# A change to a kernel

A Trainium2 kernel in raw Bass. Each change is traced through the code before it is run; then its result is given, and at the end why.

## The inputs

From the reference program:

~~~python
kernel_name = 'mk_seq_postln_d1_jaxref_r8_ac1e08'
~~~

The reference program's inputs, by name, type and shape:

~~~text
L0_attn_x: float32 [16, 256, 128]
L0_attn_in_w: float32 [128, 256]
L0_attn_in_b: float32 [256]
L0_attn_conv_w: float32 [256, 1, 4]
L0_attn_conv_b: float32 [256]
L0_attn_A_log: float32 [16]
L0_attn_B_mat: float32 [16, 256]
L0_attn_C_mat: float32 [16, 256]
L0_attn_D_vec: float32 [256]
L0_attn_gate_w: float32 [128, 256]
L0_attn_gate_b: float32 [256]
L0_attn_dt1_w: float32 [256, 16]
L0_attn_dt1_b: float32 [16]
L0_attn_dt2_w: float32 [16, 256]
L0_attn_dt2_b: float32 [256]
L0_attn_out_w: float32 [256, 128]
L0_attn_out_b: float32 [128]
L0_ffn_wqkv: float32 [2, 128, 1536]
L0_ffn_q_scale: float32 [2, 64]
L0_ffn_k_scale: float32 [2, 64]
L0_ffn_wo: float32 [2, 512, 128]
L0_ffn_ln_g: float32 [2, 128]
L0_ffn_ln_b: float32 [2, 128]
L0_ffn_w1: float32 [2, 128, 682]
L0_ffn_b1: float32 [2, 682]
L0_ffn_w2: float32 [2, 341, 128]
L0_ffn_b2: float32 [2, 128]
~~~

## The kernel

This version passes the check below. Parts that the changes do not touch are left out, as marked.

~~~python
from contextlib import ExitStack
import concourse.bass as bass
from concourse import mybir
F32 = mybir.dt.float32
BF16 = mybir.dt.bfloat16
ALU = mybir.AluOpType
ACT = mybir.ActivationFunctionType
AX = mybir.AxisListType
P = 128
D = 128
DI = 256
HALF = DI // P
NST = 16
RANK = 16
TAPS = 4
BATCH, SEQ = 16, 256
SEQS = 2
GROUPS = BATCH // SEQS
TOK = SEQS * SEQ
TILES = TOK // P
SEQP = SEQ + 1
LAYERS, HEADS, DH, WIN = 2, 8, 64, 64
INNER = HEADS * DH
PAIRS = HEADS // 2
HID = int(D * 4 * 2 / 3)
CH = [(0, 128), (128, 128), (256, HID - 256)]
NCH = len(CH)
QK_SCALE = 8.0
EPS = 1e-5
A_RING = 3
R_RING = 3
MASKED = -3.0e38
PV = {}
PV_COLS = 0
for _name, _n in (("in_b", HALF), ("gate_b", HALF), ("conv_b", HALF), ("conv_w", HALF * TAPS),
                  ("D", HALF), ("dt1_b", 1), ("dt2_b", HALF), ("B", HALF * NST), ("C", HALF * NST),
                  ("ln_g", LAYERS), ("ln_b", LAYERS), ("b1a", LAYERS * NCH), ("b1g", LAYERS * NCH)):
    PV[_name] = PV_COLS
    PV_COLS += _n
BV = {}
BV_COLS = 0
for _name, _n in (("A_log", NST), ("out_b", D), ("qk_scale", LAYERS * 2 * DH), ("b2", LAYERS * D)):
    BV[_name] = BV_COLS
    BV_COLS += _n
def build(nc, t, out):
    with ExitStack() as ctx:
        def sb(name, shape, dt=F32):
            return ctx.enter_context(nc.sbuf_tensor(name, shape, dt))
        class Signal:
            def __init__(self, name, per=1):
                self.sem = ctx.enter_context(nc.semaphore(name))
                self.per = per
        def need(eng, signal, g, n=None):
            eng.wait_ge(signal.sem, g * signal.per + (signal.per if n is None else n))
        def did(ins, signal):
            ins.then_inc(signal.sem, 1)
        in_w = sb("in_w", [P, DI])
        gate_w = sb("gate_w", [P, DI])
# ... lines 59 to 73 left out
        rope_s = sb("rope_s", [P, LAYERS, 2, 2, DH])
        diag = sb("diag", [P, HALF, NST + 1, P])
        negA = sb("negA", [P, NST])
        rA = sb("rA", [P, NST])
        wsum = sb("wsum", [P, HALF, NST + 1])
        half_cw = sb("half_cw", [P, HALF * TAPS])
        half_cb = sb("half_cb", [P, HALF])
        half_gb = sb("half_gb", [P, HALF])
# ... lines 82 to 87 left out
        hu = sb("hu", [P, HALF * SEQS, SEQ])
        th = sb("th", [P, HALF * SEQS, SEQ])
        gate = sb("gate", [P, HALF * SEQS, SEQ])
        u = sb("u", [P, HALF * SEQS, SEQP])
        du = sb("du", [P, HALF * SEQS, SEQP])
        delta = sb("delta", [P, HALF * SEQS, SEQ])
        dt1_s = sb("dt1_s", [RANK, TOK])
        decay = sb("decay", [P, A_RING, HALF * SEQS, SEQP])
        scan = sb("scan", [P, R_RING, HALF * SEQS, SEQP])
# ... lines 97 to 102 left out
        x1c = sb("x1c", [P, TILES, D])
# ... lines 104 to 130 left out
        Y = [ctx.enter_context(nc.psum_tensor(f"Y{i}", [P, TOK], F32)) for i in range(HALF)]
        M = ctx.enter_context(nc.psum_tensor("M", [P, TOK], F32))
        F = [ctx.enter_context(nc.psum_tensor(f"F{i}", [P, TOK], F32)) for i in range(5)]
        w_in = ctx.enter_context(nc.semaphore("weights_in"))
        out_done = ctx.enter_context(nc.semaphore("out_done"))
        xT_in = ctx.enter_context(nc.semaphore("xT_in"))
        xres_in = ctx.enter_context(nc.semaphore("xres_in"))
# ... lines 138 to 151 left out
        du_sb = Signal("du_sb")
# ... lines 153 to 159 left out
        delta_sb = Signal("delta_sb")
        decay_sb = Signal("decay_sb", NST)
        scan_sb = Signal("scan_sb", NST)
        scan_used = Signal("scan_used", NST - 1)
        y_ps = Signal("y_ps", HALF)
        yg_sb = Signal("yg_sb", HALF)
        mo_ps = Signal("mo_ps")
        xb_sb = Signal("xb_sb")
        m_sum = Signal("m_sum")
# ... lines 169 to 173 left out
        x1_taken = Signal("x1_taken", 2)
        TS = LAYERS * TILES
# ... lines 176 to 207 left out
        f_rstd = Signal("f_rstd", LAYERS + 1)
# ... lines 209 to 219 left out
        def col(name, i=0, rows=P):
            return pv[0:rows, PV[name] + i:PV[name] + i + 1]
        def seqs(ap):
            return ap.rearrange("p (s l) -> p s l", s=SEQS)
        W_IN = [0]
        block = ctx.enter_context(nc.Block())
        @block.sync
        def _(sp):
            loads = [(in_w[:, :], t["in_w"]), (gate_w[:, :], t["gate_w"]),
# ... lines 229 to 243 left out
            for dst, src in loads:
                sp.dma_start(dst, src).then_inc(w_in, 16)
            W_IN[0] = 16 * len(loads)
            def load_x(g):
                sp.dma_start(xT[:, :], t["xT"][g]).then_inc(xT_in, 16)
                sp.dma_start(xres[:, :, :], t["x"][g].rearrange("(t p) d -> p t d", p=P)).then_inc(xres_in, 16)
            load_x(0)
            with sp.Fori(1, GROUPS) as g:
                sp.wait_ge(g_ps.sem, g * g_ps.per)
                sp.wait_ge(x1_sb.sem, g)
                load_x(g)
                sp.wait_ge(out_sb.sem, g)
                sp.dma_start(out[g - 1].rearrange("(t p) d -> p t d", p=P), outb[:, :, :]).then_inc(out_done, 16)
            need(sp, out_sb, GROUPS - 1)
            sp.dma_start(out[GROUPS - 1].rearrange("(t p) d -> p t d", p=P), outb[:, :, :]).then_inc(out_done, 16)
            sp.wait_ge(out_done, 16 * GROUPS)
        @block.gpsimd
        def _(pool):
            pool.memset(expo[:, :], -0.5).then_inc(expo_ready.sem, 1)
            pool.wait_ge(expo_ready.sem, 1)
            pool.wait_ge(zeros_ready.sem, 1)
            pool.wait_ge(w_in, W_IN[0])
            def bias(g):
                pool.wait_ge(xres_in, g * 16 + 16)
                did(pool.tensor_tensor(xres[:, :, :], xres[:, :, :],
                                       bv[:, BV["out_b"]:BV["out_b"] + D].unsqueeze(1).to_broadcast((P, TILES, D)),
                                       ALU.add), xb_sb)
            def rstd(dst, ve, done):
                did(pool.tensor_tensor(dst[:, :], ve[:, :], expo[:, 0:TILES], ALU.pow), done)
            def mamba_norm(g):
                need(pool, m_var, g)
                rstd(m_rs, m_ve, m_rstd)
            def take_x1(g):
                need(pool, x1_sb, g)
                for dst in (xf, x1c):
                    did(pool.tensor_tensor(dst[:, :, :], x1[:, :, :],
                                           zero[:, :].unsqueeze(1).to_broadcast((P, TILES, D)), ALU.add), x1_taken)
            def rope(g, l, i):
                n = l * TILES + i
                need(pool, ssc_sb, g, n + 1)
# ... lines 284 to 303 left out
                did(pool.tensor_tensor(flat, flat, rn[:, :].unsqueeze(2).to_broadcast((P, 2 * HEADS, DH)),
                                       ALU.mult), qk_sb)
            def ffn_norm(g, l):
                need(pool, f_var, g, l + 1)
                rstd(f_rs, f_ve, f_rstd)
            def ffn_bias(g, l):
                need(pool, x2_sb, g, l + 1)
                if l == 0:
                    pool.wait_ge(out_done, g * 16)
                did(pool.tensor_tensor(outb[:, :, :], xf[:, :, :],
                                       bv[:, BV["b2"] + l * D:BV["b2"] + (l + 1) * D].unsqueeze(1)
                                       .to_broadcast((P, TILES, D)), ALU.add), xb2_sb)
            with pool.Fori(0, GROUPS) as g:
                bias(g)
                mamba_norm(g)
                take_x1(g)
                for l in range(LAYERS):
                    for i in range(TILES):
                        rope(g, l, i)
                    ffn_bias(g, l)
                    ffn_norm(g, l)
                ffn_norm(g, LAYERS)
        @block.scalar
        def _(act):
            act.wait_ge(w_in, W_IN[0])
            act.activation(negA[:, :], bv[:, BV["A_log"]:BV["A_log"] + NST], ACT.Exp).then_inc(a_exp.sem, 1)
            act.wait_ge(setup_done.sem, 1)
            act.wait_ge(zeros_ready.sem, 1)
            def mamba_in(g):
                for h in range(HALF):
                    need(act, u_ps, g, h + 1)
                    did(act.activation(upre[:, h * SEQS:(h + 1) * SEQS, TAPS - 1:], seqs(Y[h][:, :]),
                                       ACT.Identity, bias=col("in_b", h)), upre_sb)
                for h in range(HALF):
                    need(act, g_ps, g, h + 1)
                    did(act.activation(gate[:, h * SEQS:(h + 1) * SEQS, :], seqs((M, Y[0])[h][:, :]),
                                       ACT.Identity, bias=half_gb[:, h:h + 1], scale=0.5), gh_sb)
                need(act, gh_sb, g)
                need(act, conv, g)
                did(act.activation(th[:, :, :], hu[:, :, :], ACT.Tanh), th_u)
                need(act, u_sb, g)
                did(act.activation(th[:, :, :], gate[:, :, :], ACT.Tanh), th_g)
            def mamba_dt(g):
                need(act, d1_ps, g)
                did(act.activation(dt1_s[:, :], M[0:RANK, :], ACT.Identity, bias=col("dt1_b", 0, RANK)), d1_sb)
                need(act, gate_sb, g)
                for h in range(HALF):
                    need(act, z_ps, g, h + 1)
                    did(act.activation(th[:, h * SEQS:(h + 1) * SEQS, :], seqs((Y[1], M)[h][:, :]),
                                       ACT.Abs, bias=col("dt2_b", h)), za_sb)
                need(act, za_sb, g)
                did(act.activation(th[:, :, :], th[:, :, :], ACT.Exp, scale=-1.0), e_sb)
                need(act, e_sb, g)
                did(act.activation(th[:, :, :], th[:, :, :], ACT.Ln, bias=1.0), l_sb)
            def mamba_decay(g, n):
                if n == 0:
                    need(act, delta_sb, g)
                if n >= A_RING:
                    need(act, scan_sb, g, n - A_RING + 1)
                did(act.activation(decay[:, n % A_RING, :, 1:], delta[:, :, :], ACT.Exp,
                                   scale=negA[:, n:n + 1]), decay_sb)
            def layer_in(g, l):
                need(act, ht_ps, g, l + 1)
                act.activation(hT[0:D // 2, :, :], seqs(F[2][0:D // 2, :]), ACT.Copy)
                did(act.activation(hT[D // 2:D, :, 1:], seqs(F[2][D // 2:D, :])[:, :, 0:SEQ - 1], ACT.Copy), ht_sb)
            def squares(g, l, i):
                n = l * TILES + i
                if n:
                    need(act, ss_sb, g, n)
                for a in range(2):
                    need(act, qkv_ps, g, 3 * n + a + 1)
                    did(act.activation(sq[:, a, :], F[a][:, :], ACT.Square), sq_sb)
                need(act, qkv_ps, g, 3 * n + 3)
                if l > 0:
                    need(act, o_ps, g, n - TILES + 1)
                    need(act, ve_sb, g, TILES + TILES // 2)
                did(act.activation(v_odd[:, i, :], F[2][:, :], ACT.Copy), v_sb)
            def probs_T(g, l, i):
                n = l * TILES + i
                need(act, pT_ps, g, 2 * n + 2)
                if n:
                    need(act, o_ps, g, n)
                did(act.activation(probT[:, 1::2, :], F[4][:, :].rearrange("p (h x) -> p h x", x=P), ACT.Copy), pTo_sb)
            def qk_T(g, l, i):
                n = l * TILES + i
                s, j = i // 2, i % 2
                if n >= 2:
                    need(act, s_ps, g, 2 * n - 2)
                need(act, qkT_ps, g, 2 * n + 1)
                did(act.activation(qT[:, i % 2], F[3][:, :].rearrange("p (c x) -> p c x", x=P), ACT.Copy), qkT_sb)
                need(act, qkT_ps, g, 2 * n + 2)
                did(act.activation(kT[:, s, :, WIN + j * P:WIN + (j + 1) * P],
                                   F[4][:, :].rearrange("p (c x) -> p c x", x=P), ACT.Copy), qkT_sb)
            def softmax(g, l, i):
                n = l * TILES + i
                if n:
                    need(act, pT_ps, g, 2 * n)
                if n >= 2:
                    need(act, rden_sb, g, n - 1)
                for a in range(2):
                    need(act, nmax_sb, g, 2 * n + a + 1)
                    for c in range(PAIRS):
                        h = 2 * c + a
                        ins = act.activation(prob[:, h, :], F[3 + a][:, c * P:(c + 1) * P], ACT.Exp,
                                             bias=nmax[:, i % 2, h:h + 1], accum_out=den[:, i % 2, h:h + 1])
                    did(ins, prob_sb)
            def out_T(g, l, i):
                n = l * TILES + i
                need(act, oT_ps, g, n + 1)
                if l > 0:
                    need(act, wo_ps, g, l)
                did(act.activation(oT[:, i], F[2][:, :].rearrange("p (c x) -> p c x", x=P), ACT.Copy), oT_sb)
            def norm_T(g, l):
                need(act, hnT_ps, g, l + 1)
                did(act.activation(hnT[:, :], F[1][:, :], ACT.Identity, bias=col("ln_b", l),
                                   scale=col("ln_g", l)), hnT_sb)
            def gelus(g, l):
                if l > 0:
                    need(act, w2_ps, g, l)
                for c, (_, n) in enumerate(CH):
                    k = l * NCH + c
                    need(act, up_ps, g, 2 * k + 1)
                    did(act.activation(hid[0:n, c, :], F[(3, 0, 2)[c]][0:n, :], ACT.Gelu,
                                       bias=col("b1g", l * NCH + c, n)), gelu_sb)
            with act.Fori(0, GROUPS) as g:
                mamba_in(g)
                mamba_dt(g)
                for n in range(NST):
                    mamba_decay(g, n)
                for l in range(LAYERS):
                    layer_in(g, l)
                    for s in range(TILES + 2):
                        if s < TILES:
                            squares(g, l, s)
                        if 0 <= s - 2:
                            probs_T(g, l, s - 2)
                        if 0 <= s - 1 < TILES:
                            qk_T(g, l, s - 1)
                            softmax(g, l, s - 1)
                        if 0 <= s - 2:
                            out_T(g, l, s - 2)
                    norm_T(g, l)
                    gelus(g, l)
        @block.vector
        def _(dve):
            def once(ins, count=[0]):
                count[0] += 1
                ins.then_inc(setup.sem, 1)
                dve.wait_ge(setup.sem, count[0])
            dve.memset(zero[:, :], 0.0)
            dve.memset(u[:, :, 0:1], 0.0)
# ... lines 455 to 458 left out
            dve.memset(kT[:, :, :, 0:WIN], 0.0)
            dve.memset(v_even[:, :, :], 0.0).then_inc(zeros_ready.sem, 1)
            dve.wait_ge(w_in, W_IN[0])
            dve.wait_ge(zeros_ready.sem, 1)
            dve.wait_ge(a_exp.sem, 1)
            once(dve.tensor_scalar(negA[:, :], negA[:, :], -1.0, None, ALU.mult))
            once(dve.reciprocal(rA[:, :], negA[:, :]))
            w = wsum[:, :, 0:NST]
            once(dve.tensor_tensor(w, pv[:, PV["B"]:PV["B"] + HALF * NST].rearrange("p (h n) -> p h n", h=HALF),
                                   pv[:, PV["C"]:PV["C"] + HALF * NST].rearrange("p (h n) -> p h n", h=HALF), ALU.mult))
            once(dve.tensor_tensor(w, w, rA[:, :].unsqueeze(1).to_broadcast((P, HALF, NST)), ALU.mult))
            once(dve.tensor_reduce(wsum[:, :, NST], w, AX.X, ALU.add))
            once(dve.tensor_tensor(wsum[:, :, NST], pv[:, PV["D"]:PV["D"] + HALF], wsum[:, :, NST], ALU.subtract))
            for h in range(HALF):
                for n in range(NST + 1):
                    ins = dve.tensor_scalar(diag[:, h, n, :], ident[:, :], wsum[:, h, n:n + 1], None, ALU.mult)
            once(ins)
            once(dve.tensor_scalar(half_cw[:, :], pv[:, PV["conv_w"]:PV["conv_w"] + HALF * TAPS], 0.5, None, ALU.mult))
            once(dve.tensor_scalar(half_cb[:, :], pv[:, PV["conv_b"]:PV["conv_b"] + HALF], 0.5, None, ALU.mult))
            once(dve.tensor_scalar(half_gb[:, :], pv[:, PV["gate_b"]:PV["gate_b"] + HALF], 0.5, None, ALU.mult))
            for l in range(LAYERS):
                for j in range(2):
# ... lines 481 to 483 left out
                    for b in range(2):
                        lo, hi = b * DH // 2, (b + 1) * DH // 2
                        other = slice((1 - b) * DH // 2, (2 - b) * DH // 2)
                        once(dve.tensor_tensor(rope_s[:, l, j, :, lo:hi], rope_s[:, l, j, :, lo:hi],
                                               sc[:, :, other], ALU.mult))
            dve.engine_nop().then_inc(setup_done.sem, 1)
            def convolve(g):
                for h in range(HALF):
                    ab = slice(h * SEQS, (h + 1) * SEQS)
                    need(dve, upre_sb, g, h + 1)
                    k = h * TAPS
                    did(dve.tensor_scalar(hu[:, ab, :], upre[:, ab, 0:SEQ], half_cw[:, k:k + 1], half_cb[:, h:h + 1],
                                          ALU.mult, ALU.add), conv)
                    for c in range(1, TAPS):
                        need(dve, conv, g, k + c)
                        did(dve.scalar_tensor_tensor(out=hu[:, ab, :], in0=upre[:, ab, c:c + SEQ],
                                                     scalar=half_cw[:, k + c:k + c + 1], in1=hu[:, ab, :],
                                                     op0=ALU.mult, op1=ALU.add), conv)
                need(dve, th_u, g)
                did(dve.scalar_tensor_tensor(out=u[:, :, 1:], in0=th[:, :, :], scalar=1.0, in1=hu[:, :, :],
                                             op0=ALU.add, op1=ALU.mult), u_sb)
                need(dve, th_g, g)
                did(dve.scalar_tensor_tensor(out=gate[:, :, :], in0=th[:, :, :], scalar=1.0, in1=gate[:, :, :],
                                             op0=ALU.add, op1=ALU.mult), gate_sb)
                need(dve, u_sb, g)
                did(dve.tensor_tensor(du[:, :, 1:], u[:, :, 1:], u[:, :, 0:SEQ], ALU.subtract), du_sb)
            def step_size(g):
                for h in range(HALF):
                    need(dve, za_sb, g, h + 1)
# ... lines 513 to 515 left out
                need(dve, zr_sb, g)
                did(dve.tensor_tensor(delta[:, :, :], hu[:, :, :], th[:, :, :], ALU.add), delta_sb)
            def scan_state(g, n):
                if n == 0:
                    need(dve, du_sb, g)
                need(dve, decay_sb, g, n + 1)
                if n >= R_RING:
                    need(dve, scan_used, g, n - R_RING + 1)
                did(dve.tensor_tensor_scan(scan[:, n % R_RING].rearrange("p a l -> p (a l)"),
                                           du[:, :, :].rearrange("p a l -> p (a l)"),
                                           decay[:, n % A_RING].rearrange("p a l -> p (a l)"),
                                           0.0, ALU.add, ALU.mult), scan_sb)
            def gated(g):
                for h in range(HALF):
                    need(dve, y_ps, g, h + 1)
                    ab = slice(h * SEQS, (h + 1) * SEQS)
                    did(dve.tensor_tensor(gate[:, ab, :], seqs(Y[h][:, :]), gate[:, ab, :], ALU.mult), yg_sb)
            def normalise(dst, src, mv, rs, sig):
                for i in range(TILES):
                    ins = dve.tensor_scalar(dst[:, i, :], src[:, i, :], mv[:, i, 0:1], rs[:, i:i + 1],
                                            ALU.subtract, ALU.mult)
                did(ins, sig)
            def mamba_out(g):
# ... lines 539 to 551 left out
                need(dve, m_aggr, g)
                did(dve.tensor_scalar(m_ve[:, :], m_mv[:, :, 1], EPS, None, ALU.add), m_var)
                need(dve, m_rstd, g)
                dve.wait_ge(x1_taken.sem, g * x1_taken.per)
                normalise(x1, xres, m_mv, m_rs, x1_sb)
            def rope(g, l, i):
                n = l * TILES + i
                need(dve, sq_sb, g, 2 * n + 2)
# ... lines 560 to 569 left out
                for a in range(2):
# ... lines 571 to 576 left out
                    did(dve.tensor_tensor(qs[:, a, :].rearrange("p (h b x) -> p h b x", b=2, x=DH // 2),
                                          swap, sin, ALU.mult), rope_mul)
            def probs_T(g, l, i):
                n = l * TILES + i
                need(dve, pT_ps, g, 2 * n + 1)
                if n:
                    need(dve, o_ps, g, n)
                did(dve.tensor_copy(probT[:, 0::2, :], F[3][:, :].rearrange("p (h x) -> p h x", x=P)), pTe_sb)
                need(dve, prob_sb, g, 2 * n + 2)
                if n:
                    need(dve, o_sb, g, n)
                did(dve.reciprocal(rden[:, :], den[:, i % 2, :]), rden_sb)
            def attended(g, l, i):
                n = l * TILES + i
                need(dve, o_ps, g, n + 1)
                need(dve, rden_sb, g, n + 1)
                if n:
                    need(dve, oT_ps, g, n)
                did(dve.tensor_tensor(o_s[:, :].rearrange("p (h x) -> p h x", x=DH),
                                      F[2][:, :].rearrange("p (h x) -> p h x", x=DH),
                                      rden[:, :].unsqueeze(2).to_broadcast((P, HEADS, DH)), ALU.mult), o_sb)
            def row_max(g, l, i):
                n = l * TILES + i
                if n >= 2:
                    need(dve, prob_sb, g, 2 * (n - 1))
                for a in range(2):
                    need(dve, s_ps, g, 2 * n + a + 1)
                    did(dve.tensor_reduce(nmax[:, i % 2, a::2], F[3 + a][:, :].rearrange("p (c x) -> p c x", x=P),
                                          AX.X, ALU.max, negate=True), nmax_sb)
            def attn_out(g, l):
                need(dve, wo_ps, g, l + 1)
                did(dve.tensor_tensor(xf[:, :, :], F[2][:, :].rearrange("p (t d) -> p t d", d=D), xf[:, :, :],
# ... lines 609 to 629 left out
                did(ins, hn_sb)
            def hidden(g, l):
                for c, (_, n) in enumerate(CH):
                    k = l * NCH + c
# ... lines 634 to 640 left out
                did(dve.tensor_tensor(xf[:, :, :], F[4][:, :].rearrange("p (t d) -> p t d", d=D), outb[:, :, :],
                                      ALU.add), x3_sb)
            def final(g):
                need(dve, x3_sb, g)
                need(dve, x1_taken, g)
# ... lines 646 to 655 left out
                need(dve, f_aggr, g)
                did(dve.tensor_scalar(f_ve[:, :], f_mv[:, :, 1], EPS, None, ALU.add), f_var)
                need(dve, f_rstd, g, LAYERS + 1)
                normalise(outb, x1c, f_mv, f_rs, out_sb)
            with dve.Fori(0, GROUPS) as g:
                convolve(g)
                step_size(g)
                for n in range(NST):
                    scan_state(g, n)
                gated(g)
                mamba_out(g)
                for l in range(LAYERS):
                    for s in range(TILES + 2):
                        if 0 <= s - 2:
                            probs_T(g, l, s - 2)
                        if s < TILES:
                            rope(g, l, s)
                        if 0 <= s - 2:
                            attended(g, l, s - 2)
                        if 0 <= s - 1 < TILES:
                            row_max(g, l, s - 1)
                    attn_out(g, l)
                    hidden(g, l)
                final(g)
        @block.tensor
        def _(pe):
            pe.wait_ge(w_in, W_IN[0])
            pe.wait_ge(setup_done.sem, 1)
            pe.wait_ge(zeros_ready.sem, 1)
            def mm(dst, lhsT, rhs, start=True, stop=True):
                return pe.matmul(dst, lhsT, rhs, start=start, stop=stop, skip_group_check=True)
            def mamba_in(g):
                pe.wait_ge(xT_in, g * 16 + 16)
                pe.wait_ge(yg_sb.sem, g * yg_sb.per)
                pe.wait_ge(m_sum.sem, g * m_sum.per)
                for h in range(HALF):
                    did(mm(Y[h][:, :], in_w[:, h * P:(h + 1) * P], xT[:, :]), u_ps)
                for h in range(HALF):
                    if h == 1:
                        need(pe, upre_sb, g, 1)
                    did(mm((M, Y[0])[h][:, :], gate_w[:, h * P:(h + 1) * P], xT[:, :]), g_ps)
                need(pe, u_sb, g)
                need(pe, gh_sb, g)
                for h in range(HALF):
                    ins = mm(M[0:RANK, :], dt1_w[:, h, :], u[:, h * SEQS:(h + 1) * SEQS, 1:], h == 0, h == HALF - 1)
                did(ins, d1_ps)
                need(pe, upre_sb, g)
                need(pe, d1_sb, g)
                for h in range(HALF):
                    did(mm((Y[1], M)[h][:, :], dt2_w[:, h * P:(h + 1) * P], dt1_s[:, :]), z_ps)
                need(pe, zr_sb, g)
                for h in range(HALF):
                    mm(Y[h][:, :], diag[:, h, NST, :], u[:, h * SEQS:(h + 1) * SEQS, 1:], True, False)
            def mamba_y(g, n):
                need(pe, scan_sb, g, n + 1)
                for h in range(HALF):
# ... lines 712 to 715 left out
                if n < NST - 1:
                    did(ins, scan_used)
            def mamba_out(g):
                need(pe, yg_sb, g)
                for i in range(TILES):
                    s, j = i // 2, i % 2
                    for h in range(HALF):
                        ins = mm(M[:, i * D:(i + 1) * D], gate[:, h * SEQS + s, j * P:(j + 1) * P], out_w[:, h, :],
                                 h == 0, h == HALF - 1)
                did(ins, mo_ps)
            def layer_in(g, l):
                if l == 0:
                    pe.wait_ge(x1_taken.sem, g * x1_taken.per + 1)
                else:
                    need(pe, x3_sb, g, l)
                for i in range(TILES):
                    ins = pe.transpose(F[2][:, i * P:(i + 1) * P], xf[:, i, :], ident[:, :])
                did(ins, ht_ps)
            def qkv(g, l, i):
                n = l * TILES + i
                if i == 0:
                    need(pe, ht_sb, g, l + 1)
                else:
                    need(pe, rope_mul, g, 2 * n)
                if i >= 3:
                    need(pe, oT_sb, g, n - 2)
                s, j = i // 2, i % 2
                for a in range(3):
                    if a == 2 and 0 < i < 3:
                        need(pe, v_sb, g, n)
                    did(mm(F[a][:, :], hT[:, s, j * P:(j + 1) * P], wqkv[:, l, a * INNER:(a + 1) * INNER]), qkv_ps)
            def probs_T(g, l, i):
                n = l * TILES + i
                for a in range(2):
                    need(pe, prob_sb, g, 2 * n + a + 1)
                    for c in range(PAIRS):
                        ins = pe.transpose(F[3 + a][:, c * P:(c + 1) * P], prob[:, 2 * c + a, :], ident[:, :])
                    did(ins, pT_ps)
            def qk_T(g, l, i):
                n = l * TILES + i
                need(pe, qk_sb, g, n + 1)
                for a in range(2):
                    if i >= 1:
                        need(pe, (pTe_sb, pTo_sb)[a], g, n)
                    for c in range(PAIRS):
                        ins = pe.transpose(F[3 + a][:, c * P:(c + 1) * P], qk[:, i % 2, a, c * P:(c + 1) * P],
                                           ident[:, :])
                    did(ins, qkT_ps)
            def weighted(g, l, i):
                n = l * TILES + i
                need(pe, pTe_sb, g, n + 1)
                need(pe, pTo_sb, g, n + 1)
                need(pe, ve_sb, g, n + 1 + (n + 1) // 2)
                if i < 2:
                    need(pe, v_sb, g, n + 3)
                else:
                    need(pe, oT_sb, g, n)
                for h in range(HEADS):
                    for wd in range(2):
                        v = (v_even, v_odd)[wd]
                        ins = mm(F[2][wd * WIN:(wd + 1) * WIN, h * DH:(h + 1) * DH],
                                 probT[:, h, wd * WIN:(wd + 1) * WIN], v[:, i, h * DH:(h + 1) * DH], h == 0, h == HEADS - 1)
                did(ins, o_ps)
            def scores(g, l, i):
                n = l * TILES + i
                s, j = i // 2, i % 2
                need(pe, qkT_sb, g, 2 * n + 2)
                for a in range(2):
                    rows = slice(a * DH, (a + 1) * DH)
                    mm(F[3 + a][:, :], identb[:, :],
                       mask[:, j, :].unsqueeze(1).to_broadcast((P, PAIRS, P)), True, False)
                    for c in range(PAIRS):
                        for wd in range(2):
                            at = j * P + wd * WIN
                            keys = kT[rows, s, c, at:at + 2 * WIN]
                            if wd == 0:
                                keys = keys.rearrange("p (b x) -> p b x", b=2)[:, ::-1, :]
                            ins = mm(F[3 + a][wd * WIN:(wd + 1) * WIN, c * P:(c + 1) * P],
                                     qT[rows, i % 2, c, wd * WIN:(wd + 1) * WIN], keys, False, c == PAIRS - 1)
                    did(ins, s_ps)
            def out_T(g, l, i):
                n = l * TILES + i
                need(pe, o_sb, g, n + 1)
                for c in range(INNER // P):
                    ins = pe.transpose(F[2][:, c * P:(c + 1) * P], o_s[:, c * P:(c + 1) * P], ident[:, :])
                did(ins, oT_ps)
            def attn_out(g, l):
                need(pe, oT_sb, g, (l + 1) * TILES)
                for i in range(TILES):
                    for c in range(INNER // P):
                        ins = mm(F[2][:, i * D:(i + 1) * D], oT[:, i, c, :], wo[:, l, c, :],
                                 c == 0, c == INNER // P - 1)
                did(ins, wo_ps)
                need(pe, x2_sb, g, l + 1)
                for i in range(TILES):
                    dst = F[0][:, i * D // 2:(i + 1) * D // 2]
                    ins = mm(dst, shift[:, :], xf[:, i, D // 2:], True, i % 2 == 0)
                    if i % 2:
                        ins = mm(dst, carry[:, :], xf[:, i - 1, D // 2:], False, True)
                did(ins, sh_ps)
                need(pe, hn_sb, g, l + 1)
                for i in range(TILES):
                    ins = pe.transpose(F[1][:, i * P:(i + 1) * P], hn[:, i, :], ident[:, :])
                did(ins, hnT_ps)
            def ffn(g, l):
                need(pe, hnT_sb, g, l + 1)
                need(pe, pTe_sb, g, (l + 1) * TILES)
# ... lines 823 to 831 left out
                        ins = mm(F[4][:, i * D:(i + 1) * D], hid[0:n, c, i * P:(i + 1) * P], w2[0:n, l, c, :],
                                 c == 0, c == NCH - 1)
                did(ins, w2_ps)
            with pe.Fori(0, GROUPS) as g:
                mamba_in(g)
                for n in range(NST):
                    mamba_y(g, n)
                mamba_out(g)
                for l in range(LAYERS):
                    layer_in(g, l)
                    for s in range(TILES + 2):
                        if s < TILES:
                            qkv(g, l, s)
                        if 0 <= s - 2:
                            probs_T(g, l, s - 2)
                        if 0 <= s - 1 < TILES:
                            qk_T(g, l, s - 1)
                        if 0 <= s - 2:
                            weighted(g, l, s - 2)
                        if 0 <= s - 1 < TILES:
                            scores(g, l, s - 1)
                        if 0 <= s - 2:
                            out_T(g, l, s - 2)
                    attn_out(g, l)
                    ffn(g, l)
def _consts():
    import numpy as np
    import ml_dtypes
    half = np.arange(0, DH, 2, dtype=np.float32)
# ... lines 861 to 875 left out
    own, before = j <= i, j >= i
# ... lines 877 to 886 left out
def kernel(**inputs):
# ... lines 888 to 893 left out
    def halves(v):
        return v.reshape(HALF, P, -1).transpose(1, 0, 2).reshape(P, -1)
# ... lines 896 to 914 left out
    t = {k[3:]: nc.dram_tensor(k, v.shape, mybir.dt.from_np(v.dtype), kind="ExternalInput").ap()
         for k, v in arrays.items()}
    out = nc.dram_tensor("out", (GROUPS, TOK, D), F32, kind="ExternalOutput").ap()
# ... lines 918 to 921 left out
~~~

## The check

Each version is built for the chip and then run in the instruction-level simulator with its race detector on. The run must end, and the outputs must be finite and agree with the reference within bounds. A version can fail by a data race, a semaphore race, a deadlock, NaN or inf, wrong values, a read of memory that it has not written, or a refusal by the build. The simulator fills memory that was never written with NaN and refuses most reads of bytes that still belong to an earlier tile. The race detector takes semaphore waits and drains, with what follows from them, as order. Queue order serves between TensorE's matmuls and transposes, except in the row-tile case below; on another engine it does not order a compute instruction's write after an earlier compute instruction's read, whatever the distance. It also counts as data races, when nothing orders them, two engines on one PSUM bank and 32-partition quadrant, reads included; two matmuls from different row tiles of one tiling mode into one bank and quadrant; and two Pool instructions in which different Q7 cores both read or both write the same 16 partitions, the cores being counted from each operand's start partition. A wait on an engine's compute instruction covers its earlier compute instructions. Most reads of SBUF or PSUM bytes last written under another tensor's name are refused, padding included.

## Change 1, to the kernel above

~~~diff
--- before.py
+++ after.py
@@ -30,6 +30,7 @@
 A_RING = 3
 R_RING = 3
 MASKED = -3.0e38
+TINY_A = 1e-6
 PV = {}
 PV_COLS = 0
 for _name, _n in (("in_b", HALF), ("gate_b", HALF), ("conv_b", HALF), ("conv_w", HALF * TAPS),
@@ -42,6 +43,43 @@
 for _name, _n in (("A_log", NST), ("out_b", D), ("qk_scale", LAYERS * 2 * DH), ("b2", LAYERS * D)):
     BV[_name] = BV_COLS
     BV_COLS += _n
+def order():
+    yield "mamba", "enter", ()
+    for l in range(LAYERS):
+        yield "ffn", "layer_in", (l,)
+        for s in range(TILES + 2):
+            yield "ffn", "slot", (l, s)
+            if l == 0:
+                if s == 0:
+                    yield "mamba", "activate", ()
+                elif s == 1:
+                    yield "mamba", "rank", ()
+                elif s == 2:
+                    yield "mamba", "step_size", ()
+                elif s == 3:
+                    yield "mamba", "skip", ()
+            at = SCANS_AT[l][s]
+            for n in range(at[0], at[1]):
+                yield "mamba", "state", (n,)
+        yield "ffn", "attn_out", (l,)
+        for n in range(*SCANS_AT[l][TILES + 2]):
+            yield "mamba", "state", (n,)
+        yield "ffn", "ffn", (l,)
+        for n in range(*SCANS_AT[l][TILES + 3]):
+            yield "mamba", "state", (n,)
+    yield "ffn", "final", ()
+    yield "mamba", "leave", ()
+def _spread():
+    counts = [[0, 0, 0, 1, 1, 1, 1, 1], [1, 1, 1, 1, 2, 2, 2, 1]]
+    at, out = 0, []
+    for row in counts:
+        out.append([])
+        for c in row:
+            out[-1].append((at, at + c))
+            at += c
+    assert at == NST
+    return out
+SCANS_AT = _spread()
 def build(nc, t, out):
     with ExitStack() as ctx:
         def sb(name, shape, dt=F32):
@@ -51,7 +89,9 @@
                 self.sem = ctx.enter_context(nc.semaphore(name))
                 self.per = per
         def need(eng, signal, g, n=None):
-            eng.wait_ge(signal.sem, g * signal.per + (signal.per if n is None else n))
+            n = signal.per if n is None else n
+            if n or not isinstance(g, int) or g:
+                eng.wait_ge(signal.sem, g * signal.per + n)
         def did(ins, signal):
             ins.then_inc(signal.sem, 1)
         in_w = sb("in_w", [P, DI])
@@ -75,6 +115,13 @@
         diag = sb("diag", [P, HALF, NST + 1, P])
         negA = sb("negA", [P, NST])
         rA = sb("rA", [P, NST])
+        halfA = sb("halfA", [P, NST])
+        tiny = sb("tiny", [P, NST])
+        keep = sb("keep", [P, NST])
+        expand = sb("expand", [P, NST])
+        any_tiny = sb("any_tiny", [P, 1])
+        none_tiny = sb("none_tiny", [P, 1])
+        flag = sb("flag", [P, 1], mybir.dt.int32)
         wsum = sb("wsum", [P, HALF, NST + 1])
         half_cw = sb("half_cw", [P, HALF * TAPS])
         half_cb = sb("half_cb", [P, HALF])
@@ -160,6 +207,7 @@
         delta_sb = Signal("delta_sb")
         decay_sb = Signal("decay_sb", NST)
         scan_sb = Signal("scan_sb", NST)
+        series = Signal("series_steps", 5 * NST)
         scan_used = Signal("scan_used", NST - 1)
         y_ps = Signal("y_ps", HALF)
         yg_sb = Signal("yg_sb", HALF)
@@ -222,6 +270,16 @@
         def seqs(ap):
             return ap.rearrange("p (s l) -> p s l", s=SEQS)
         W_IN = [0]
+        def run(eng, mamba, ffn):
+            def turn(gm, gf):
+                for who, step, args in order():
+                    part, g = (mamba, gm) if who == "mamba" else (ffn, gf)
+                    if g is not None and step in part:
+                        part[step](g, *args)
+            turn(0, None)
+            with eng.Fori(1, GROUPS) as g:
+                turn(g, g - 1)
+            turn(None, GROUPS - 1)
         block = ctx.enter_context(nc.Block())
         @block.sync
         def _(sp):
@@ -256,7 +314,7 @@
                 sp.dma_start(out[g - 1].rearrange("(t p) d -> p t d", p=P), outb[:, :, :]).then_inc(out_done, 16)
             need(sp, out_sb, GROUPS - 1)
             sp.dma_start(out[GROUPS - 1].rearrange("(t p) d -> p t d", p=P), outb[:, :, :]).then_inc(out_done, 16)
-            sp.wait_ge(out_done, 16 * GROUPS)
+            sp.wait_ge(out_done, 16 * (GROUPS + 1))
         @block.gpsimd
         def _(pool):
             pool.memset(expo[:, :], -0.5).then_inc(expo_ready.sem, 1)
@@ -309,20 +367,17 @@
             def ffn_bias(g, l):
                 need(pool, x2_sb, g, l + 1)
                 if l == 0:
-                    pool.wait_ge(out_done, g * 16)
+                    pool.wait_ge(out_done, g * 16 + 16)
                 did(pool.tensor_tensor(outb[:, :, :], xf[:, :, :],
                                        bv[:, BV["b2"] + l * D:BV["b2"] + (l + 1) * D].unsqueeze(1)
                                        .to_broadcast((P, TILES, D)), ALU.add), xb2_sb)
-            with pool.Fori(0, GROUPS) as g:
-                bias(g)
-                mamba_norm(g)
-                take_x1(g)
-                for l in range(LAYERS):
-                    for i in range(TILES):
-                        rope(g, l, i)
-                    ffn_bias(g, l)
-                    ffn_norm(g, l)
-                ffn_norm(g, LAYERS)
+            def slot(g, l, i):
+                if i < TILES:
+                    rope(g, l, i)
+            run(pool, {"enter": bias, "leave": mamba_norm},
+                {"layer_in": lambda g, l: take_x1(g) if l == 0 else None, "slot": slot,
+                 "attn_out": lambda g, l: (ffn_bias(g, l), ffn_norm(g, l)),
+                 "final": lambda g: ffn_norm(g, LAYERS)})
         @block.scalar
         def _(act):
             act.wait_ge(w_in, W_IN[0])
@@ -338,14 +393,16 @@
                     need(act, g_ps, g, h + 1)
                     did(act.activation(gate[:, h * SEQS:(h + 1) * SEQS, :], seqs((M, Y[0])[h][:, :]),
                                        ACT.Identity, bias=half_gb[:, h:h + 1], scale=0.5), gh_sb)
+            def mamba_silu(g):
                 need(act, gh_sb, g)
                 need(act, conv, g)
                 did(act.activation(th[:, :, :], hu[:, :, :], ACT.Tanh), th_u)
                 need(act, u_sb, g)
                 did(act.activation(th[:, :, :], gate[:, :, :], ACT.Tanh), th_g)
-            def mamba_dt(g):
+            def mamba_rank(g):
                 need(act, d1_ps, g)
                 did(act.activation(dt1_s[:, :], M[0:RANK, :], ACT.Identity, bias=col("dt1_b", 0, RANK)), d1_sb)
+            def mamba_dt(g):
                 need(act, gate_sb, g)
                 for h in range(HALF):
                     need(act, z_ps, g, h + 1)
@@ -425,25 +482,19 @@
                     need(act, up_ps, g, 2 * k + 1)
                     did(act.activation(hid[0:n, c, :], F[(3, 0, 2)[c]][0:n, :], ACT.Gelu,
                                        bias=col("b1g", l * NCH + c, n)), gelu_sb)
-            with act.Fori(0, GROUPS) as g:
-                mamba_in(g)
-                mamba_dt(g)
-                for n in range(NST):
-                    mamba_decay(g, n)
-                for l in range(LAYERS):
-                    layer_in(g, l)
-                    for s in range(TILES + 2):
-                        if s < TILES:
-                            squares(g, l, s)
-                        if 0 <= s - 2:
-                            probs_T(g, l, s - 2)
-                        if 0 <= s - 1 < TILES:
-                            qk_T(g, l, s - 1)
-                            softmax(g, l, s - 1)
-                        if 0 <= s - 2:
-                            out_T(g, l, s - 2)
-                    norm_T(g, l)
-                    gelus(g, l)
+            def slot(g, l, s):
+                if s < TILES:
+                    squares(g, l, s)
+                if 0 <= s - 2:
+                    probs_T(g, l, s - 2)
+                if 0 <= s - 1 < TILES:
+                    qk_T(g, l, s - 1)
+                    softmax(g, l, s - 1)
+                if 0 <= s - 2:
+                    out_T(g, l, s - 2)
+            run(act, {"enter": mamba_in, "activate": mamba_silu, "rank": mamba_rank, "step_size": mamba_dt,
+                      "state": mamba_decay},
+                {"layer_in": layer_in, "slot": slot, "attn_out": norm_T, "ffn": gelus})
         @block.vector
         def _(dve):
             def once(ins, count=[0]):
@@ -461,13 +512,24 @@
             dve.wait_ge(w_in, W_IN[0])
             dve.wait_ge(zeros_ready.sem, 1)
             dve.wait_ge(a_exp.sem, 1)
+            once(dve.tensor_scalar(tiny[:, :], negA[:, :], TINY_A, None, ALU.is_lt))
+            once(dve.tensor_reduce(any_tiny[:, :], tiny[:, :], AX.X, ALU.max))
+            once(dve.tensor_copy(flag[:, :], any_tiny[:, :]))
+            once(dve.tensor_scalar(none_tiny[:, :], any_tiny[:, :], -1.0, 1.0, ALU.mult, ALU.add))
             once(dve.tensor_scalar(negA[:, :], negA[:, :], -1.0, None, ALU.mult))
-            once(dve.reciprocal(rA[:, :], negA[:, :]))
+            once(dve.tensor_scalar(halfA[:, :], negA[:, :], 0.5, None, ALU.mult))
+            once(dve.tensor_scalar(keep[:, :], tiny[:, :], -1.0, 1.0, ALU.mult, ALU.add))
+            once(dve.tensor_tensor(rA[:, :], negA[:, :], keep[:, :], ALU.mult))
+            once(dve.tensor_tensor(rA[:, :], rA[:, :], tiny[:, :], ALU.add))
+            once(dve.reciprocal(rA[:, :], rA[:, :]))
+            once(dve.tensor_tensor(expand[:, :], rA[:, :], keep[:, :], ALU.mult))
+            once(dve.tensor_scalar(rA[:, :], rA[:, :], none_tiny[:, :], any_tiny[:, :], ALU.mult, ALU.add))
             w = wsum[:, :, 0:NST]
             once(dve.tensor_tensor(w, pv[:, PV["B"]:PV["B"] + HALF * NST].rearrange("p (h n) -> p h n", h=HALF),
                                    pv[:, PV["C"]:PV["C"] + HALF * NST].rearrange("p (h n) -> p h n", h=HALF), ALU.mult))
             once(dve.tensor_tensor(w, w, rA[:, :].unsqueeze(1).to_broadcast((P, HALF, NST)), ALU.mult))
             once(dve.tensor_reduce(wsum[:, :, NST], w, AX.X, ALU.add))
+            once(dve.tensor_scalar(wsum[:, :, NST], wsum[:, :, NST], none_tiny[:, :], None, ALU.mult))
             once(dve.tensor_tensor(wsum[:, :, NST], pv[:, PV["D"]:PV["D"] + HALF], wsum[:, :, NST], ALU.subtract))
             for h in range(HALF):
                 for n in range(NST + 1):
@@ -487,6 +549,8 @@
                         once(dve.tensor_tensor(rope_s[:, l, j, :, lo:hi], rope_s[:, l, j, :, lo:hi],
                                                sc[:, :, other], ALU.mult))
             dve.engine_nop().then_inc(setup_done.sem, 1)
+            dve.engine_nop().then_inc(out_done, 16)
+            has_tiny = dve.value_load(flag[0:1, 0:1], min_val=0, max_val=1)
             def convolve(g):
                 for h in range(HALF):
                     ab = slice(h * SEQS, (h + 1) * SEQS)
@@ -499,6 +563,7 @@
                         did(dve.scalar_tensor_tensor(out=hu[:, ab, :], in0=upre[:, ab, c:c + SEQ],
                                                      scalar=half_cw[:, k + c:k + c + 1], in1=hu[:, ab, :],
                                                      op0=ALU.mult, op1=ALU.add), conv)
+            def activate(g):
                 need(dve, th_u, g)
                 did(dve.scalar_tensor_tensor(out=u[:, :, 1:], in0=th[:, :, :], scalar=1.0, in1=hu[:, :, :],
                                              op0=ALU.add, op1=ALU.mult), u_sb)
@@ -516,15 +581,34 @@
                 need(dve, zr_sb, g)
                 did(dve.tensor_tensor(delta[:, :, :], hu[:, :, :], th[:, :, :], ALU.add), delta_sb)
             def scan_state(g, n):
-                if n == 0:
-                    need(dve, du_sb, g)
-                need(dve, decay_sb, g, n + 1)
-                if n >= R_RING:
-                    need(dve, scan_used, g, n - R_RING + 1)
-                did(dve.tensor_tensor_scan(scan[:, n % R_RING].rearrange("p a l -> p (a l)"),
-                                           du[:, :, :].rearrange("p a l -> p (a l)"),
-                                           decay[:, n % A_RING].rearrange("p a l -> p (a l)"),
-                                           0.0, ALU.add, ALU.mult), scan_sb)
+                def inputs_ready():
+                    if n == 0:
+                        need(dve, du_sb, g)
+                    need(dve, decay_sb, g, n + 1)
+                    if n >= R_RING:
+                        need(dve, scan_used, g, n - R_RING + 1)
+                state = scan[:, n % R_RING].rearrange("p a l -> p (a l)")
+                a = decay[:, n % A_RING]
+                with dve.If(has_tiny == 0):
+                    inputs_ready()
+                    did(dve.tensor_tensor_scan(state, du[:, :, :].rearrange("p a l -> p (a l)"),
+                                               a.rearrange("p a l -> p (a l)"), 0.0, ALU.add, ALU.mult), scan_sb)
+                with dve.Else():
+                    inputs_ready()
+                    did(dve.tensor_scalar(hu[:, :, :], delta[:, :, :], halfA[:, n:n + 1], 1.0, ALU.mult, ALU.add), series)
+                    need(dve, series, g, 5 * n + 1)
+                    did(dve.scalar_tensor_tensor(out=hu[:, :, :], in0=hu[:, :, :], scalar=tiny[:, n:n + 1],
+                                                 in1=delta[:, :, :], op0=ALU.mult, op1=ALU.mult), series)
+                    did(dve.tensor_scalar(th[:, :, :], a[:, :, 1:], 1.0, expand[:, n:n + 1], ALU.subtract, ALU.mult),
+                        series)
+                    need(dve, series, g, 5 * n + 3)
+                    did(dve.tensor_tensor(hu[:, :, :], hu[:, :, :], th[:, :, :], ALU.add), series)
+                    need(dve, series, g, 5 * n + 4)
+                    did(dve.tensor_tensor(du[:, :, 1:], hu[:, :, :], u[:, :, 1:], ALU.mult), series)
+                    need(dve, series, g, 5 * n + 5)
+                    did(dve.tensor_tensor_scan(state, a.rearrange("p a l -> p (a l)"),
+                                               du[:, :, :].rearrange("p a l -> p (a l)"), 0.0, ALU.mult, ALU.add),
+                        scan_sb)
             def gated(g):
                 for h in range(HALF):
                     need(dve, y_ps, g, h + 1)
@@ -552,7 +636,7 @@
                 need(dve, m_aggr, g)
                 did(dve.tensor_scalar(m_ve[:, :], m_mv[:, :, 1], EPS, None, ALU.add), m_var)
                 need(dve, m_rstd, g)
-                dve.wait_ge(x1_taken.sem, g * x1_taken.per)
+                need(dve, x1_taken, g, 0)
                 normalise(x1, xres, m_mv, m_rs, x1_sb)
             def rope(g, l, i):
                 n = l * TILES + i
@@ -657,26 +741,18 @@
                 did(dve.tensor_scalar(f_ve[:, :], f_mv[:, :, 1], EPS, None, ALU.add), f_var)
                 need(dve, f_rstd, g, LAYERS + 1)
                 normalise(outb, x1c, f_mv, f_rs, out_sb)
-            with dve.Fori(0, GROUPS) as g:
-                convolve(g)
-                step_size(g)
-                for n in range(NST):
-                    scan_state(g, n)
-                gated(g)
-                mamba_out(g)
-                for l in range(LAYERS):
-                    for s in range(TILES + 2):
-                        if 0 <= s - 2:
-                            probs_T(g, l, s - 2)
-                        if s < TILES:
-                            rope(g, l, s)
-                        if 0 <= s - 2:
-                            attended(g, l, s - 2)
-                        if 0 <= s - 1 < TILES:
-                            row_max(g, l, s - 1)
-                    attn_out(g, l)
-                    hidden(g, l)
-                final(g)
+            def slot(g, l, s):
+                if 0 <= s - 2:
+                    probs_T(g, l, s - 2)
+                if s < TILES:
+                    rope(g, l, s)
+                if 0 <= s - 2:
+                    attended(g, l, s - 2)
+                if 0 <= s - 1 < TILES:
+                    row_max(g, l, s - 1)
+            run(dve, {"enter": convolve, "activate": activate, "step_size": step_size, "state": scan_state,
+                      "leave": lambda g: (gated(g), mamba_out(g))},
+                {"slot": slot, "attn_out": attn_out, "ffn": hidden, "final": final})
         @block.tensor
         def _(pe):
             pe.wait_ge(w_in, W_IN[0])
@@ -686,23 +762,26 @@
                 return pe.matmul(dst, lhsT, rhs, start=start, stop=stop, skip_group_check=True)
             def mamba_in(g):
                 pe.wait_ge(xT_in, g * 16 + 16)
-                pe.wait_ge(yg_sb.sem, g * yg_sb.per)
-                pe.wait_ge(m_sum.sem, g * m_sum.per)
+                need(pe, yg_sb, g, 0)
+                need(pe, m_sum, g, 0)
                 for h in range(HALF):
                     did(mm(Y[h][:, :], in_w[:, h * P:(h + 1) * P], xT[:, :]), u_ps)
                 for h in range(HALF):
                     if h == 1:
                         need(pe, upre_sb, g, 1)
                     did(mm((M, Y[0])[h][:, :], gate_w[:, h * P:(h + 1) * P], xT[:, :]), g_ps)
+            def mamba_rank(g):
                 need(pe, u_sb, g)
                 need(pe, gh_sb, g)
                 for h in range(HALF):
                     ins = mm(M[0:RANK, :], dt1_w[:, h, :], u[:, h * SEQS:(h + 1) * SEQS, 1:], h == 0, h == HALF - 1)
                 did(ins, d1_ps)
+            def mamba_z(g):
                 need(pe, upre_sb, g)
                 need(pe, d1_sb, g)
                 for h in range(HALF):
                     did(mm((Y[1], M)[h][:, :], dt2_w[:, h * P:(h + 1) * P], dt1_s[:, :]), z_ps)
+            def mamba_skip(g):
                 need(pe, zr_sb, g)
                 for h in range(HALF):
                     mm(Y[h][:, :], diag[:, h, NST, :], u[:, h * SEQS:(h + 1) * SEQS, 1:], True, False)
@@ -725,7 +804,7 @@
                 did(ins, mo_ps)
             def layer_in(g, l):
                 if l == 0:
-                    pe.wait_ge(x1_taken.sem, g * x1_taken.per + 1)
+                    need(pe, x1_taken, g, 1)
                 else:
                     need(pe, x3_sb, g, l)
                 for i in range(TILES):
@@ -832,28 +911,22 @@
                         ins = mm(F[4][:, i * D:(i + 1) * D], hid[0:n, c, i * P:(i + 1) * P], w2[0:n, l, c, :],
                                  c == 0, c == NCH - 1)
                 did(ins, w2_ps)
-            with pe.Fori(0, GROUPS) as g:
-                mamba_in(g)
-                for n in range(NST):
-                    mamba_y(g, n)
-                mamba_out(g)
-                for l in range(LAYERS):
-                    layer_in(g, l)
-                    for s in range(TILES + 2):
-                        if s < TILES:
-                            qkv(g, l, s)
-                        if 0 <= s - 2:
-                            probs_T(g, l, s - 2)
-                        if 0 <= s - 1 < TILES:
-                            qk_T(g, l, s - 1)
-                        if 0 <= s - 2:
-                            weighted(g, l, s - 2)
-                        if 0 <= s - 1 < TILES:
-                            scores(g, l, s - 1)
-                        if 0 <= s - 2:
-                            out_T(g, l, s - 2)
-                    attn_out(g, l)
-                    ffn(g, l)
+            def slot(g, l, s):
+                if s < TILES:
+                    qkv(g, l, s)
+                if 0 <= s - 2:
+                    probs_T(g, l, s - 2)
+                if 0 <= s - 1 < TILES:
+                    qk_T(g, l, s - 1)
+                if 0 <= s - 2:
+                    weighted(g, l, s - 2)
+                if 0 <= s - 1 < TILES:
+                    scores(g, l, s - 1)
+                if 0 <= s - 2:
+                    out_T(g, l, s - 2)
+            run(pe, {"enter": mamba_in, "rank": mamba_rank, "step_size": mamba_z, "skip": mamba_skip,
+                     "state": mamba_y, "leave": mamba_out},
+                {"layer_in": layer_in, "slot": slot, "attn_out": attn_out, "ffn": ffn})
 def _consts():
     import numpy as np
     import ml_dtypes
~~~

### Trace

1. Hunks in order.
- `TINY_A`, `order()`, `_spread()`: one step sequence for all engines and `SCANS_AT`.
- `need`: drops a constant wait of 0.
- New SBUF: `halfA`, `tiny`, `keep`, `expand` [P,16]; `any_tiny`, `none_tiny`, `flag` [P,1]. New semaphore `series`.
- `run`: prologue turn(0,None), loop turn(g,g-1), epilogue turn(None,7).
- SP's last wait becomes 16*(GROUPS+1); Pool's `out_done` wait becomes g*16+16; a DVE nop adds 16 to it.
- Pool, ACT, DVE and PE loops become `run` tables; `mamba_in`, `mamba_dt` and `convolve` are split.
- DVE setup: tiny-A arithmetic on `negA`, `rA`, `wsum`; `value_load`; If/Else in `scan_state`.
- Several `wait_ge(g*per)` become `need(...,0)` or `need(...,1)`.

2. Do the counts cover all states? Row 0 sums to 5 and row 1 to 11, so 16 = NST. Each row has 8 = TILES+4 entries, matching indices s = 0..5, 6 and 7. State 0 falls in layer 0, s=3, after "skip" is yielded, so `mm(Y[h]..., diag[:, h, NST, :], ..., True, False)` opens each Y bank before `mamba_y`. Closed.

3. Can the shared order deadlock? One turn: PE `mamba_in` waits `yg_sb` and `m_sum` of the previous turn; its h=1 gate matmul waits `upre_sb` 1, which ACT's first loop in the same step gives. DVE `convolve` needs only `upre_sb`. In "activate", ACT makes `th_u`, DVE makes `u_sb`, ACT then `th_g`, DVE `gate_sb` and `du_sb`. In "rank", PE needs `u_sb` and `gh_sb`, ACT needs `d1_ps`. In "step_size", PE gives `z_ps`, ACT `za_sb`, `e_sb`, `l_sb`, DVE `zr_sb` and `delta_sb`. "skip" needs `zr_sb`. Every wait points to the same or an earlier step, except where signals alternate inside a step in the order written.
State n=3: ACT waits `scan_sb` 1, DVE waits `scan_used` 1; both are from state 0. State 15: `scan_sb` 13 and `scan_used` 13 of 15. The ffn steps keep their relative order. DVE `attn_out` ends at `did(ins, hn_sb)`, which PE consumes in the same step. Parts of it are left out.

4. SP: iteration g waits `g_ps`, then `x1_sb` at g, from "leave" of turn g-1; it loads x(g), then waits `out_sb` g, from "final" of ffn g-1 in turn g. "enter" of turn g needs only the load. For g=7 the load comes after out[5] is issued, and final(5) sits in turn 6, before that turn's "leave". The epilogue's final(7) is met by `need(sp, out_sb, GROUPS - 1)`. No cycle.

5. `out_done`: is a wait met by different increments? The nop gives 16. Pool ffn g=0 waits 16; out[0] cannot be issued before `out_sb` 1, which follows that Pool bias through final(0). For g=3 the wait is 64: the nop plus out[0..2]. out[3] needs final(3), which is behind this wait. g=7 waits 128: nop plus seven stores. SP ends on 144 = 16*9. The nop precedes `out_sb` on DVE, so SP's first store is ordered after it. The Trainium skill's DMA page asks for a dedicated semaphore that is 0 at first DMA use; here it holds 16. That is a hardware-use risk; the printed values themselves are deterministic.

6. Does overlapping leave ffn buffers unordered across groups? x1(g) is written in "leave" after final(g-1) on DVE, and waits `x1_taken` of g-1 (2g), produced at `layer_in` of turn g. `take_x1` waits `x1_sb` before overwriting `xf` and `x1c`, covering DVE's final(g-1). PE's `layer_in` waits `x1_taken` 2g+1, so F[2] and all later F, `hT` and `sq` writes stand behind the previous group's end. Pool `outb` waits for the store. PSUM: Y0, Y1 and M belong to mamba, F0..F4 to ffn; eight banks with no sharing. Closed.

7. Do mamba buffers survive a turn? ACT's `upre` write waits `u_ps`, which follows `yg_sb` of g-1, hence every DVE convolution, scan and `delta` write of g-1. The `gate` write waits `g_ps`, after PE's `mo_ps` matmuls. DVE's `hu` in `convolve` waits `upre_sb`, covering the earlier delta read. `u` waits `th_u`, and PE's earlier reads of `u` precede `u_ps`. `delta` stands behind `za_sb`, covering ACT's decays. `scan` slots 0..2 follow PE's old reads through the same `u_ps` chain. `decay` slots 0..2 wait `delta_sb`. Closed.

8. Setup arithmetic. `tiny` is taken while `negA` holds exp(A_log), after `a_exp`. `once` orders each write before the next read, and `flag` is written and waited for before `value_load`. With no tiny A: keep=1, rA = 1/negA, none_tiny=1, any_tiny=0, so rA*1+0 and the `wsum` factor 1 leave the old numbers. With any tiny A: rA=1, giving weights B*C and skip D. `expand` uses rA before that override, so 1/A is kept. Both forms agree with the recurrence. Every operand is DVE on SBUF, and the scalars are fp32 [P,1] or immediates. The new tensors' sizes add up to 268 bytes per partition.

9. Then branch: same scan, same waits, same `scan_sb`. Else branch: `series` steps 1, 2, 3 (hu, hu, th), 4 (sum), 5 (du) match the waits 5n+1, +3, +4, +5; totals are 80 per group = 5*NST. Is rewriting `du` ordered after the preceding scan's read? `inputs_ready` at n reaches `scan_sb` n-2 via ACT, and `scan_used` n-2. Scan n-1 reads `du`, and nothing waited on covers it before `tensor_tensor(du[:, :, 1:], ...)`. On DVE a write after an earlier read needs a wait, so this is a race when Else runs.

10. Does Else run? It needs exp(A_log) < 1e-6 in `flag[0:1]`, that is A_log below about -13.8. The inputs' generator is not printed. The passing code's `rA` = 1/A and differenced `du` would amplify rounding badly at such A, and yet its values agree, so ordinary A is likely and the Then branch executes. The race stays latent.

11. `need` with g=0 constants: `yg_sb`, `m_sum` and `x1_taken` at 0 are skipped in the prologue; in the loop g starts at 1, so g*per+0 is nonzero. `need(pe, x1_taken, g, 1)` with g-1=0 waits 1. PE row tiles: `mamba_z` uses 16 rows into Y1 and M only, waits `upre_sb` and `d1_sb` first, and neighbouring ffn matmuls hit F banks. No new conflict.

12. Weighing: the order is acyclic, the cross-group hazards are covered, and the executed arithmetic reduces to the old. The riskiest new access is the x1 write overlapped with ffn, closed by `need(dve, x1_taken, g, 0)`. Remaining doubts are the Else race if A were tiny, the nop's +16 on a DMA semaphore, and left-out lines of `mamba_out`, `final` and `hidden`. The forecast is a pass.

Verdict before the run: it passes the check (chance of passing: 83 in 100).

### Result

The version passed the check.

## Why change 1 passed

A near version failed with a data race:

~~~text
RaceCondition: Single-core race (core 0)
READ(x1c) without proper synchronization with prior op WRITE(x1c) which is Pool instruction #325, but this READ is only synchronized with Pool instructions through #323.
Prior Instruction I-323 :  PL TensorTensor out=[dt.float32@x1c_set:[[512, 128], [1, 512]]] in=[dt.float32@x1_set:[[512, 128], [1, 512]], dt.float32@zero_set:[[128, 128], [0, 4], [1, 128]]] op=AluOpType.add  update:S[x1_taken]++1
[cut]
~~~

From that version to this one:

~~~diff
--- before.py
+++ after.py
@@ -68,7 +68,6 @@
         for n in range(*SCANS_AT[l][TILES + 3]):
             yield "mamba", "state", (n,)
-        if l == LAYERS - 1:
-            yield "mamba", "leave", ()
     yield "ffn", "final", ()
+    yield "mamba", "leave", ()
 def _spread():
     counts = [[0, 0, 0, 1, 1, 1, 1, 1], [1, 1, 1, 1, 2, 2, 2, 1]]
~~~

`order()` yields `"ffn", "final"` before `"mamba", "leave"`. In turn g the vector engine therefore runs `final(g-1)`, ending in `normalise(outb, x1c, f_mv, f_rs, out_sb)`, before the `normalise(x1, xres, m_mv, m_rs, x1_sb)` of `leave(g)`. Pool overwrites `x1c` only in `take_x1(g)`, behind `need(pool, x1_sb, g)`. The check's rule that a wait on an engine's compute instruction covers its earlier compute instructions makes that wait cover the last read of the old `x1c`.

The near version yields `leave` first. `x1_sb` for g is then already given while `final(g-1)` still runs. For g = 7 no `enter` follows, so Pool's last tie to that `final` is the `f_rstd` operation, and `normalise` reads `x1c` only after waiting for it. Pool can go on to `take_x1(7)` and write `xf` and `x1c` with that read unordered. For g from 1 to 6, `bias(g+1)` comes first on Pool, and it waits for a load that SP issues only after the `out_sb` of `final(g-1)`.

The message names this write: a Pool add from `x1` and `zero` into `x1c`, updating `x1_taken`. It says the read is synchronized only through Pool #323, while the write is #325. #323 is likely that `rstd` and the instruction between likely the `xf` copy. The message does not name the reader; it is likely the one in `final`.

The trace in hindsight. The forecast was right. Step 6 decided it: "`take_x1` waits `x1_sb` before overwriting `xf` and `x1c`, covering DVE's final(g-1)". Its opening gives the order that this hangs on ("after final(g-1) on DVE"), but step 12 gave the riskiest access to the `x1` write instead.

Step 9 is false: "nothing waited on covers it". `need(dve, series, g, 5 * n + 4)` waits for a vector instruction issued after scan n-1, so under the check's rule it covers that scan's read of `du`; the Else branch has no such race. Steps 10 and 12 carry the false race on ("The race stays latent").

Step 10 guessed the inputs; which branch ran is not shown. Steps 3, 6 and 8 rested partly on left-out lines. The pass settles the deadlock doubts in the simulator; the 16 on `out_done` before its first DMA stays open on a chip.

To carry over. When two groups are overlapped by a shared step order, check for each single-copy buffer that the signal releasing its next writer is issued after the old group's last read on the reading engine, since swapping two steps can release it early.
